# A change to a kernel

A Trainium2 kernel in raw Bass. Each change is traced through the code before it is run; then its result is given, and at the end why.

## The inputs

From the reference program:

~~~python
kernel_name = 'mk_conv_seq_d2_conv_nchw256_r4_748b8f'
~~~

The reference program's inputs, by name, type and shape:

~~~text
x: float32 [4, 64, 32, 32]
L0_conv_W_value: float32 [64, 64]
L0_conv_b_value: float32 [64]
L0_conv_W_off: float32 [64, 64]
L0_conv_b_off: float32 [64]
L0_conv_W_attn: float32 [64, 32]
L0_conv_b_attn: float32 [32]
L0_conv_W_out: float32 [64, 64]
L0_conv_b_out: float32 [64]
L1_conv_move0_bias: float32 [1, 64, 1, 1]
L1_conv_conv_w: float32 [64, 64, 3, 3]
L1_conv_bn_gamma: float32 [64]
L1_conv_bn_beta: float32 [64]
L1_conv_move1_bias: float32 [1, 64, 1, 1]
L1_conv_prelu_a: float32 [64]
L1_conv_move2_bias: float32 [1, 64, 1, 1]
~~~

## The kernel

This version passes the check below. Parts that the changes do not touch are left out, as marked.

~~~python
from contextlib import ExitStack
import numpy as np
import concourse.bass as bass
from concourse import mybir
F32 = mybir.dt.float32
BF16 = mybir.dt.bfloat16
I32 = mybir.dt.int32
ALU = mybir.AluOpType
ACT = mybir.ActivationFunctionType
AX = mybir.AxisListType
B, C, H, W = 4, 64, 32, 32
HEADS, POINTS = 8, 4
HD = C // HEADS
HP = HEADS * POINTS
NQ = H * W
PAIR = 2
G = B // PAIR
P = PAIR * C
YH = 2
RH = H // YH
HALF = RH * W
NCH = HALF // P
# ... lines 23 to 29 stand in the diff
VP = H + TAPS
HW = W // 2
SEG = HW + TAPS - 1
CP = W + 2
K = 3
BN_EPS = 1e-5
# ... lines 36 to 60 stand in the diff
c_avg = c_eye + P
c_dif = c_avg + P
NCONST = c_dif + P
def deformable_attention_then_binary_conv(nc, x, const, w_in, w_out, params, w_conv, w_abs, out):
    ctx = ExitStack()
    with ctx:
        def sb(name, shape, dt=F32):
            return ctx.enter_context(nc.sbuf_tensor(name, shape, dt))
        def sem(name):
            return ctx.enter_context(nc.semaphore(name))
        xs = sb("xs", [P, G, NQ])
        cst = sb("cst", [P, NCONST])
        win = sb("win", [P, 3 * PAIR * HP + P])
        wp = win[:, 0:3 * PAIR * HP].rearrange("p (k n) -> p k n", k=3)
        wv = win[:, 3 * PAIR * HP:]
# ... lines 76 to 81 stand in the diff
        wcb = sb("wcb", [P, K * K, P], BF16)
        vpad = sb("vpad", [P, G, VP, 2, SEG])
# ... lines 84 to 105 stand in the diff
        flagi = sb("flagi", [1, 1], I32)
        x1 = sb("x1", [P, G, NQ])
        sg = sb("sg", [P, G, CP, CP], BF16)
# ... lines 109 to 115 stand in the diff
        zz, zr, zq, res = (share(2 * i, 2).rearrange("p (g n) -> p g n", g=G) for i in range(4))
        gxy = share(0, 2).rearrange("p (d n) -> p d n", d=2)
        gt = share(2, 2).rearrange("p (d n) -> p d n", d=2)
        gatt, gay, ga = share(4, 1), share(5, 1), share(6, 1)
        gacc = share(0, 2, sum2[:].rearrange("p m g n -> p (m g n)")).rearrange("p (g n) -> p g n", g=G)
        banks = [ctx.enter_context(nc.psum_tensor(f"banks{i}", [P, G, HALF], F32)) for i in range(4)]
        bank = [banks[i // 2][:, i % 2, :] for i in range(8)]
        ps_w = [banks[0], banks[1]]
        ps_out = [bank[4], bank[5]]
        ps_att = bank[6]
# ... lines 126 to 132 stand in the diff
        ps_gatt = [bank[0], bank[1]]
        ps_gw = [[bank[4], bank[5]], [bank[6], bank[7]]]
        ps_gout = [[bank[0], bank[1]], [bank[2], bank[3]]]
        s_x = [sem(f"x_in{yh}") for yh in range(YH)]
        s_cst = sem("const_in")
        s_win = sem("weights_in")
        s_prm = sem("params_in")
        s_late = sem("late_weights_in")
        s_zero = sem("memsets_done")
        s_top = sem("top_ones_set")
        s_off = sem("offsets_ready")
        s_log = sem("logits_ready")
# ... lines 145 to 154 stand in the diff
        s_sum = sem("sums_ready")
        s_rec = sem("recips_ready")
        s_prob = sem("probs_ready")
# ... lines 158 to 176 stand in the diff
        s_pre = sem("bn_constants")
        s_y = sem("conv_ready")
        s_bns = sem("bn_stats_done")
        s_mv = sem("bn_aggregated")
# ... lines 181 to 197 left out
        s_gx = sem("g_x1_ready")
        s_gs = sem("g_signs_ready")
        def chunk(t, g, yh):
            return t[:, g, yh * HALF:(yh + 1) * HALF]
# ... lines 202 to 204 left out
        def rows(ap):
            return ap.rearrange("p (y x) -> p y x", x=W)
        def along(ap, d):
            n = ap.shape[1]
            return ap.unsqueeze(1).to_broadcast([P, RH, n]) if d == 0 else ap.unsqueeze(2).to_broadcast([P, n, W])
# ... lines 210 to 213 left out
        def sel_of(g):
            return cst[:, c_sel + g * P:c_sel + (g + 1) * P]
# ... lines 216 to 218 left out
        def values_of(g, yh):
            y0 = yh * RH - TAP0
            r = vpad[:, g, y0:y0 + RH, 0, -TAP0:]
            return bass.AP(r.tensor, r.offset, [r.ap[0], [2 * SEG, RH], [SEG + TAP0, 2], [1, HW + 1]])
        def both_halves(ap):
            r = rows(ap)
            return bass.AP(r.tensor, r.offset, [r.ap[0], [W, RH], [HW - 1, 2], [1, HW + 1]])
# ... lines 226 to 259 stand in the diff
                sp.dma_start(chunk_of(out, g, yh), chunk(res, g, yh)).then_inc(s_done, 16)
# ... lines 261 to 269 stand in the diff
                          start=True, stop=False, skip_group_check=True)
            def logits(yh):
                for n in range(NCH):
                    for g in range(G):
                        at = n * P + g * C
                        q = yh * HALF + n * P
# ... lines 276 to 283 stand in the diff
                    mm = pe.transpose(ps_att[:, n * P:(n + 1) * P], prob[:, yh, n * P:(n + 1) * P], cst[:, c_eye:c_eye + P])
                mm.then_inc(s_att, 1)
            def spread(t):
                pe.wait_ge(s_ap if is_gpsimds(t) else s_a, own_index(t) + 1)
# ... lines 288 to 308 stand in the diff
                    mm = pe.matmul(ps_y[yh][g][:, first_row * W:last_row * W], wcb[:, ky * K + kx, :],
                                   sg[:, g, y0:y0 + last_row - first_row, kx:kx + W], start=(ky == 0 and kx == 0),
                                   stop=(ky == K - 1 and kx == K - 1 and last_row == RH), skip_group_check=True)
                return mm
            def convolve_above(g, ky):
                convolve_row(0, g, ky, 0, RH if ky < K - 1 else RH - 1)
            def convolve_rest(g):
                convolve_row(0, g, 2, RH - 1, RH).then_inc(s_y, 1)
                for ky in range(K):
                    mm = convolve_row(1, g, ky, 0, RH)
# ... lines 319 to 383 stand in the diff
                mm.then_inc(s_gt, 1)
                with pe.Fori(0, NQ) as key:
                    pe.wait_ge(s_ga, key + 1)
                    for g in range(G):
                        for yh in range(YH):
                            mm = pe.matmul(ps_gw[yh][g][:], sel_of(g), ga[:, yh * HALF:(yh + 1) * HALF],
                                           start=True, stop=True)
                    mm.then_inc(s_gw, 1)
# ... lines 392 to 398 stand in the diff
                    for ky in range(K):
                        convolve_above(g, ky)
            pe.end_ifs()
            pe.wait_ge(s_p, products_done(NT * YH - 1, G - 1))
            for g in range(G):
                pe.wait_ge(s_sg, 3 + g)
                convolve_rest(g)
            pe.wait_ge(s_mv, 1)
            pe.matmul(ps_pair[:, 0:2], cst[:, c_avg:c_avg + P], mv[:, 0:2], start=True, stop=True)
            pe.matmul(ps_pair[:, 2:3], cst[:, c_dif:c_dif + P], mv[:, 0:1], start=True, stop=True,
# ... lines 409 to 463 stand in the diff
            nc.scalar.activation(st[:, 5:6], prm[:, p_prelu:p_prelu + 1], ACT.Identity, scale=-1.0, bias=1.0).then_inc(s_pre, 1)
# ... lines 465 to 482 stand in the diff
            nc.scalar.activation(st[:, 8:9], st[:, 7:8], ACT.Sqrt).then_inc(s_sd, 1)
            nc.scalar.activation(st[:, 15:16], st[:, 9:10], ACT.Identity, scale=-1.0).then_inc(s_shift, 1)
            act.wait_ge(s_k, 1)
            act.wait_ge(s_shift, 1)
            nc.scalar.activation(st[:, 12:13], st[:, 15:16], ACT.Identity, scale=st[:, 10:11], bias=st[:, 4:5]).then_inc(s_shift, 1)
            act.wait_ge(s_shift, 2)
            nc.scalar.activation(st[:, 13:14], st[:, 12:13], ACT.Identity, scale=prm[:, p_prelu:p_prelu + 1],
                                 bias=prm[:, p_move2:p_move2 + 1]).then_inc(s_shift, 1)
            act.wait_ge(s_shift, 3)
            for n in range(G * YH):
                yh, g = divmod(n, G)
                act.wait_ge(s_z, n + 1)
                nc.scalar.activation(chunk(zr, g, yh), chunk(zz, g, yh), ACT.Relu, bias=st[:, 12:13]).then_inc(s_r, 1)
                if n not in GPSIMD_LINES:
                    nc.scalar.activation(chunk(zq, g, yh), chunk(zz, g, yh), ACT.Identity, bias=st[:, 13:14],
                                         scale=prm[:, p_prelu:p_prelu + 1]).then_inc(s_q, 1)
        @block.gpsimd
        def _(pool):
            pool.memset(ones[:], 1.0).then_inc(s_zero, 1)
# ... lines 502 to 542 stand in the diff
                pool.wait_ge(s_z, n + 1)
                pool.tensor_scalar(chunk(zq, g, yh), chunk(zz, g, yh), prm[:, p_prelu:p_prelu + 1], st[:, 13:14], ALU.mult,
# ... lines 545 to 556 stand in the diff
            def softmax_sub(yh):
                dve.wait_ge(s_max, yh + 1)
                nc.vector.tensor_tensor(grouped(lsub[:, yh, :]), grouped(ps_log[yh][:]), spread_points(lmax[:, yh, :]),
                                        ALU.subtract).then_inc(s_sub, 1)
            def softmax_sum(yh):
                dve.wait_ge(s_exp, yh + 1)
                nc.vector.tensor_reduce(lsum[:, yh, :], grouped(ex[:, yh, :]), AX.X, ALU.add).then_inc(s_sum, 1)
            def softmax_recip(yh):
                dve.wait_ge(s_sum, yh + 1)
                nc.vector.reciprocal(lrec[:, yh, :], lsum[:, yh, :]).then_inc(s_rec, 1)
            def softmax_scale():
                dve.wait_ge(s_rec, 1)
                nc.vector.tensor_tensor(grouped(prob[:, 0, :]), grouped(ex[:, 0, :]), spread_points(lrec[:, 0, :]),
# ... lines 570 to 663 stand in the diff
                dve.wait_ge(s_gt, 1)
                for yh in range(YH):
                    nc.vector.tensor_copy(gatt[:, yh * HALF:(yh + 1) * HALF], ps_gatt[yh][:]).then_inc(s_gd, 1)
                    for d in range(2):
                        at = cst[:, c_abs:c_abs + W] if d == 0 else cst[:, c_abs + yh * RH:c_abs + (yh + 1) * RH]
                        nc.vector.tensor_tensor(rows(gxy[:, d, yh * HALF:(yh + 1) * HALF]), rows(u[:, d, yh, :]), along(at, d),
                                                ALU.add).then_inc(s_gd, 1)
                nc.vector.memset(gacc[:].rearrange("p g n -> p (g n)"), 0.0).then_inc(s_gd, 1)
                def general_hat(axis, key, times, into, base, done):
                    dve.wait_ge(s_gd, base)
                    nc.vector.tensor_scalar(gt[:, 0, :], gxy[:, axis, :], cst[:, bass.ds(c_neg + key, 1)], 1.0, ALU.add,
                                            ALU.add).then_inc(s_gd, 1)
                    dve.wait_ge(s_gd, base + 1)
                    nc.vector.tensor_scalar(gt[:, 1, :], gt[:, 0, :], -1.0, 2.0, ALU.mult, ALU.add).then_inc(s_gd, 1)
# ... lines 678 to 680 left out
                    nc.vector.scalar_tensor_tensor(out=into, in0=gt[:, 0, :], scalar=0.0, in1=times, op0=ALU.max,
                                                   op1=ALU.mult).then_inc(done, 1)
                SETUP, PER_Y, PER_X = 7, 4, 3 + G * YH
                with dve.Fori(0, H) as key_y:
                    at_y = SETUP + key_y * (PER_Y + PER_X * W)
                    general_hat(1, key_y, gatt, gay, at_y, s_gd)
                    for half in range(2):
                        with dve.Fori(0, HW) as key_x:
                            at_x = at_y + PER_Y + PER_X * HW * half + PER_X * key_x
                            general_hat(0, half * HW + key_x, gay, ga, at_x, s_ga)
                            dve.wait_ge(s_gw, W * key_y + half * HW + 1 + key_x)
                            for g in range(G):
                                first = (2 * -TAP0) * SEG + -TAP0 + half * (SEG - 1)
                                value = vpad[:, g].rearrange("p y a x -> p (y a x)")[
                                    :, bass.ds(key_y * (2 * SEG) + key_x + first, 1)]
                                for yh in range(YH):
                                    nc.vector.scalar_tensor_tensor(out=chunk(gacc, g, yh), in0=ps_gw[yh][g][:], scalar=value,
                                                                   in1=chunk(gacc, g, yh), op0=ALU.mult,
                                                                   op1=ALU.add).then_inc(s_gd, 1)
# ... lines 700 to 731 left out
            def scaled(n):
# ... lines 733 to 735 left out
                nc.vector.scalar_tensor_tensor(out=chunk(zz, g, yh), in0=ps_y[yh][g][:], scalar=st[:, 10:11], in1=chunk(x1, g, yh),
                                               op0=ALU.mult, op1=ALU.add).then_inc(s_z, 1)
            def prelu(n):
                yh, g = divmod(n, G)
                dve.wait_ge(s_r, n + 1)
                if n in GPSIMD_LINES:
                    dve.wait_ge(s_l, GPSIMD_LINES.index(n) + 1)
                else:
                    dve.wait_ge(s_q, n + 1 - len(GPSIMD_LINES))
                nc.vector.scalar_tensor_tensor(out=chunk(res, g, yh), in0=chunk(zr, g, yh), scalar=st[:, 5:6], in1=chunk(zq, g, yh),
                                               op0=ALU.mult, op1=ALU.add).then_inc(s_res, 1)
# ... lines 747 to 754 left out
def kernel(**inputs):
    import concourse.bacc as _bacc
    from concourse.bass_utils import run_bass_kernel_spmd as _run
    def get(name):
        return np.ascontiguousarray(inputs[name])
# ... lines 760 to 767 left out
    params = [get(n).reshape(C) for n in ("L0_conv_b_value", "L0_conv_b_out", "L1_conv_move0_bias", "L1_conv_bn_gamma",
                                          "L1_conv_bn_beta", "L1_conv_move1_bias", "L1_conv_prelu_a", "L1_conv_move2_bias")]
    arrays = {
        "x": get("x"),
        "const": constants(),
# ... lines 773 to 779 stand in the diff
    arrays = {n + "_dram": np.ascontiguousarray(v) for n, v in arrays.items()}
    nc = _bacc.Bacc("TRN2", target_bir_lowering=False, num_devices=1)
    args = [nc.dram_tensor(n, v.shape, F32, kind="ExternalInput").ap() for n, v in arrays.items()]
    args.append(nc.dram_tensor("out_dram", (B, C, H, W), F32, kind="ExternalOutput").ap())
# ... lines 784 to 786 left out
~~~

## The check

Each version is built for the chip and then run in the instruction-level simulator with its race detector on. The run must end, and the outputs must be finite and agree with the reference within bounds. A version can fail by a data race, a semaphore race, a deadlock, NaN or inf, wrong values, a read of memory that it has not written, or a refusal by the build. The simulator fills memory that was never written with NaN and refuses most reads of bytes that still belong to an earlier tile.

## Change 1, to the kernel above

~~~diff
--- before.py
+++ after.py
@@ -23,7 +23,9 @@
 TAPS = 4
 NT = TAPS * TAPS
 TAP0 = -2
-NPAIR = NT
+ROWS = YH * TAPS
+SUMMED = range(ROWS - 1)
+DVE_COLUMNS = [2] + [1] * (ROWS - 1)
 GPSIMD_LINES = (0, 1)
 ORDER = (1, 0, 2, 3)
 HATS = [(yh, k) for yh in range(YH) for k in ORDER]
@@ -36,25 +38,38 @@
 p_bv, p_bo, p_move0, p_gamma, p_beta, p_move1, p_prelu, p_move2 = range(8)
 p_off = 8
 p_att = p_off + 2
-NPRM = p_att + HP
+p_pos = p_att + HP
+NPRM = p_pos + W
 def constants():
     j = np.arange(W)
     second = (j >= W // 2).astype(np.float64)
-    pos = np.linspace(0.0, 1.0, W) * W - 0.5 - j - second
     sel = np.zeros((P, G, P), np.float32)
     for g in range(G):
         for i in range(PAIR):
             for h in range(HEADS):
                 row = g * C + i * HP + h * POINTS
-                sel[row:row + POINTS, g, i * C + h * HD:i * C + (h + 1) * HD] = 1.0
+                at = (i ^ g) * C + h * HD
+                sel[row:row + POINTS, g, at:at + HD] = 1.0
     eye = np.eye(C)
     avg = np.block([[eye, eye], [eye, eye]]) * 0.5
     diff = np.block([[eye, -eye], [-eye, eye]]) * 0.5
-    rows = [pos, j + second, -j, [-(TAP0 + k) for k in range(TAPS)], [0.5, -1.5]]
+    rows = [j + second, -j, [-(TAP0 + k) for k in range(TAPS)], [0.5, -1.5]]
     rows = np.tile(np.concatenate(rows)[None], (P, 1))
     return np.concatenate([rows, sel.reshape(P, G * P), np.eye(P), avg, diff], 1).astype(np.float32)
-c_pos, c_abs, c_neg = 0, W, 2 * W
-c_tap = 3 * W
+def bf16_of(v):
+    bits = np.asarray(v, np.float32).view(np.uint32)
+    return (bits & np.uint32(0xFFFF0000)).view(np.float32)
+def positions_in_parts():
+    j = np.arange(W)
+    left = (np.linspace(0.0, 1.0, W) * W - 0.5 - j - (j >= W // 2)).astype(np.float32)
+    parts = np.zeros((P, W), np.float32)
+    for n in range(3):
+        parts[n] = bf16_of(left)
+        left = left - parts[n]
+    assert not left.any()
+    return parts
+c_abs, c_neg = 0, W
+c_tap = 2 * W
 c_mid = c_tap + TAPS
 c_sel = c_mid + 2
 c_eye = c_sel + G * P
@@ -76,6 +91,8 @@
         wo = sb("wo", [P, P])
         ones = sb("ones", [P, P])
         top_ones = sb("top_ones", [P, P])
+        ones_b = sb("ones_b", [P, P], BF16)
+        pos_b = sb("pos_b", [P, W], BF16)
         prm = sb("prm", [P, NPRM])
         wcf = sb("wcf", [P, K * K * C])
         wab = sb("wab", [P, K * K * C])
@@ -84,22 +101,22 @@
         u = sb("u", [P, 2, YH, HALF])
         tab = sb("tab", [P, 2, 2, HALF])
         hat = sb("hat", [P, YH, 2, TAPS, HALF])
-        atts = sb("atts", [P, HALF])
-        ayp = sb("ayp", [P, HALF])
+        RY = 2
+        ays = sb("ays", [P, RY, HALF])
         lsub = sb("lsub", [P, YH, HALF])
         ex = sb("ex", [P, YH, HALF])
         prob = sb("prob", [P, YH, HALF])
         lmax = sb("lmax", [P, YH, HALF // POINTS])
         lsum = sb("lsum", [P, YH, HALF // POINTS])
         lrec = sb("lrec", [P, YH, HALF // POINTS])
-        RA, RAP = 4, 2
+        RA, RAP = 3, 4
         a = sb("a", [P, RA, HALF])
         ap = sb("ap", [P, RAP, HALF])
         PR = 8
         prod = sb("prod", [P, PR, G, HALF])
-        NS = 4
+        NS = 2
         sum2 = sb("sum2", [P, NS, G, HALF])
-        over = sb("over", [P, 2 * YH])
+        over_sum = sb("over", [P, 2 * YH])
         overt = sb("overt", [P, 2, HALF])
         overs = sb("overs", [P, 2, HALF])
         flag = sb("flag", [1, 2])
@@ -109,7 +126,7 @@
         wabs = sb("wabs", [P, K * K * C])
         bns = sb("bns", [P, G * YH, 6])
         mv = sb("mv", [P, 2])
-        st = sb("st", [P, 16])
+        st = sb("st", [P, 17])
         spare = prod[:].rearrange("p r g n -> p (r g n)")
         def share(i, n, of=spare):
             return of[:, i * NQ:(i + n) * NQ]
@@ -126,7 +143,7 @@
         ps_ay = bank[7]
         ps_y = [[bank[6], bank[7]], [bank[0], bank[1]]]
         ps_v = [[bank[0], bank[1]], [bank[5], bank[4]]]
-        ps_off = [[bank[4], bank[5]], [bank[5], bank[4]]]
+        ps_off = [[bank[5], bank[4]], [bank[4], bank[5]]]
         ps_log = [bank[7], bank[4]]
         ps_flag = bank[6]
         ps_pair = bank[4]
@@ -145,10 +162,10 @@
         s_v = sem("values_ready")
         s_vp = sem("upper_values_stored")
         s_vlow = sem("lower_values_stored")
+        s_pos = sem("position_parts_ready")
         s_u = sem("positions_ready")
         s_abs = sem("abs_ready")
         s_hat = sem("hats_ready")
-        s_attc = sem("turned_probs_copied")
         s_exp = sem("exp_ready")
         s_max = sem("max_ready")
         s_sub = sem("sub_ready")
@@ -158,19 +175,21 @@
         s_att = sem("probs_turned")
         s_ay = sem("ay_ready")
         s_a = sem("tap_weights_ready")
-        s_ayp = sem("gpsimd_ay_ready")
+        s_ayc = sem("ay_copied")
         s_ap = sem("gpsimd_tap_weights_ready")
         s_w = sem("spread_ready")
         s_p = sem("products_ready")
         s_s2 = sem("pair_sums_ready")
-        s_acc = sem("pair_sums_projected")
+        s_acc = sem("units_projected")
         s_ov1 = sem("over_abs")
         s_ov = sem("over_ready")
-        s_last = sem("last_pair_sums_ready")
         s_fps = sem("flag_summed")
         s_f1 = sem("flag_steps")
         s_flag = sem("flag_ready")
-        s_x1 = sem("x1_ready")
+        s_mo = sem("sign_bias_ready")
+        s_wo = sem("output_weights_in")
+        s_x1 = sem("upper_x1_ready")
+        s_x1low = sem("lower_x1_ready")
         s_sg = sem("signs_ready")
         s_wc = sem("conv_weights_ready")
         s_wab = sem("abs_weights_ready")
@@ -226,34 +245,45 @@
         def by_half_row(ap):
             return ap.rearrange("p g (n x) -> p g n x", x=HW)
         def tap_of(t):
-            yh, s = divmod(t, NT)
-            if is_gpsimds(t):
-                return yh, 0, ORDER[s // TAPS]
-            return yh, 1 + (s - s // TAPS) // TAPS, ORDER[(s - s // TAPS) % TAPS]
+            n, column = divmod(t, TAPS)
+            yh, row = divmod(n, TAPS)
+            return yh, ORDER[row], ORDER[column]
         def is_gpsimds(t):
-            return t % TAPS == TAPS - 1
+            return t % TAPS >= DVE_COLUMNS[t // TAPS]
         def own_index(t):
-            return t // TAPS if is_gpsimds(t) else t - t // TAPS
-        def tap_at(i):
-            return i + i // (TAPS - 1)
+            return sum(is_gpsimds(k) == is_gpsimds(t) for k in range(t))
+        def taps_of(gpsimd):
+            return [t for t in range(NT * YH) if is_gpsimds(t) == gpsimd]
         def weights_at(t):
             return ap[:, own_index(t) % RAP, :] if is_gpsimds(t) else a[:, own_index(t) % RA, :]
         def wait_for_hat(engine, yh, k):
             engine.wait_ge(s_hat, HATS.index((yh, k)) + 1)
         def products_done(t, g):
-            n = NT * YH - 2
-            return t + 1 if t < n else n + 2 * (t - n) + g + 1
+            return t + 1 + (g if t == NT * YH - 1 else 0)
+        def units_of(n):
+            first = TAPS * n
+            if n in SUMMED:
+                return [("tap", first + 2), ("tap", first + 3), ("sum", n)]
+            return [("tap", t) for t in range(first, first + TAPS)]
+        UNITS = [unit for n in range(ROWS) for unit in units_of(n)]
+        UPPER_UNITS = sum(len(units_of(n)) for n in range(TAPS))
+        def units_done(unit, g=G - 1):
+            at = UNITS.index(unit)
+            return at + 1 + (g if at == len(UNITS) - 1 else 0)
+        def quadrant(i, g):
+            return slice(i * C, (i + 1) * C), slice((i ^ g) * C, (i ^ g) * C + C)
         block = ctx.enter_context(nc.Block())
         @block.sync
         def _(sp):
             sp.dma_start(prm[:], params).then_inc(s_prm, 16)
             sp.dma_start(chunk(xs, 1, 0), chunk_of(x, 1, 0)).then_inc(s_x[0], 16)
-            sp.dma_start(cst[:], const).then_inc(s_cst, 16)
+            sp.dma_start(cst[:, 0:c_avg], const[:, 0:c_avg]).then_inc(s_cst, 16)
             for g in range(G):
                 sp.dma_start(chunk(xs, g, 1), chunk_of(x, g, 1)).then_inc(s_x[1], 16)
-            sp.dma_start(wo[:], w_out).then_inc(s_late, 16)
+            sp.dma_start(wo[:], w_out).then_inc(s_wo, 16)
             sp.dma_start(wcf[:], w_conv).then_inc(s_late, 16)
             sp.dma_start(wab[:], w_abs).then_inc(s_late, 16)
+            sp.dma_start(cst[:, c_avg:], const[:, c_avg:]).then_inc(s_late, 16)
             for n in range(G * YH):
                 yh, g = divmod(n, G)
                 sp.wait_ge(s_res, n + 1)
@@ -261,9 +291,13 @@
             sp.wait_ge(s_done, 16 * G * YH)
         @block.tensor
         def _(pe):
+            def base_positions(yh, d):
+                at = pos_b[:, 0:W] if d == 0 else pos_b[:, yh * RH:(yh + 1) * RH]
+                pe.matmul(ps_off[yh][d][:], ones_b[:], along(at, d), start=True, stop=False, skip_group_check=True)
             def offsets(yh, d):
                 for g in range(G):
-                    mm = pe.matmul(ps_off[yh][d][g * C:(g + 1) * C, :], wp[:, d, :], chunk(xs, g, yh), start=True, stop=True)
+                    mm = pe.matmul(ps_off[yh][d][g * C:(g + 1) * C, :], wp[:, d, :], chunk(xs, g, yh), start=False, stop=True,
+                                   skip_group_check=True)
                 mm.then_inc(s_off, 1)
             def logits_bias(yh):
                 pe.matmul(ps_log[yh][:], top_ones[:], prm[:, p_att:p_att + HP].unsqueeze(1).to_broadcast([P, HALF // HP, HP]),
@@ -276,8 +310,12 @@
                         mm = pe.matmul(ps_log[yh][:, at:at + C], xs[:, g, q:q + P], wp[:, 2, :], start=False,
                                        stop=(n == NCH - 1 and g == G - 1), skip_group_check=True)
                 mm.then_inc(s_log, 1)
-            def values(yh, g):
-                pe.matmul(ps_v[yh][g][:], wv, chunk(xs, g, yh), start=True, stop=True).then_inc(s_v, 1)
+            def values(yh):
+                for g in range(G):
+                    for i in range(PAIR):
+                        rows_in, rows_out = quadrant(i, g)
+                        mm = pe.matmul(ps_v[yh][g][rows_out], wv[rows_in, rows_in], chunk(xs, g, yh)[rows_in], start=True, stop=True)
+                mm.then_inc(s_v, 1)
             def turn(yh):
                 pe.wait_ge(s_prob, yh + 1)
                 for n in range(NCH):
@@ -288,21 +326,44 @@
                 if t >= 2:
                     pe.wait_ge(s_p, products_done(t - 2, G - 1))
                 for g in range(G):
-                    rows_of_g = slice(g * C, (g + 1) * C)
-                    mm = pe.matmul(ps_w[t % 2][:, g, :], sel_of(g)[rows_of_g], weights_at(t)[rows_of_g], start=True, stop=True)
+                    rows_in = slice(g * C, (g + 1) * C)
+                    for i in range(PAIR):
+                        rows_out = slice(i * C, (i + 1) * C)
+                        mm = pe.matmul(ps_w[t % 2][rows_out, g, :], sel_of(g)[rows_in, rows_out], weights_at(t)[rows_in],
+                                       start=True, stop=True)
                 mm.then_inc(s_w, 1)
-            def project(n, g):
-                if n == 0 and g == 0:
-                    pe.wait_ge(s_late, 48)
+            def carry_x(yh):
+                if yh == 0:
                     pe.wait_ge(s_vlow, 2)
-                if n == NPAIR // 2:
-                    pe.wait_ge(s_x1, g + 1)
-                if n < NPAIR - 1:
+                else:
+                    pe.wait_ge(s_x1, 2)
+                for g in range(G):
+                    for i in range(PAIR):
+                        rows_of_i = slice(i * C, (i + 1) * C)
+                        pe.matmul(ps_out[g][rows_of_i], cst[rows_of_i, c_eye + i * C:c_eye + (i + 1) * C],
+                                  chunk(xs, g, yh)[rows_of_i], start=True, stop=False, skip_group_check=True)
+            def project_image(source, g, last):
+                for i in range(PAIR):
+                    rows_in, rows_out = quadrant(i, g)
+                    mm = pe.matmul(ps_out[g][rows_out], wo[rows_in, rows_in], source[rows_in, g, :], start=False, stop=last,
+                                   skip_group_check=True)
+                return mm
+            def project(unit):
+                kind, n = unit
+                if unit == UNITS[0]:
+                    pe.wait_ge(s_wo, 16)
+                last = unit in (UNITS[UPPER_UNITS - 1], UNITS[-1])
+                if kind == "sum":
                     pe.wait_ge(s_s2, n + 1)
+                    source = sum2[:, n % NS]
                 else:
-                    pe.wait_ge(s_last, g + 1)
-                pe.matmul(ps_out[g], wo[:], sum2[:, n % NS, g, :], start=(n % (NPAIR // 2) == 0),
-                          stop=(n % (NPAIR // 2) == NPAIR // 2 - 1)).then_inc(s_acc, 1)
+                    pe.wait_ge(s_p, products_done(n, 0))
+                    source = prod[:, n % PR]
+                mm = project_image(source, 0, last)
+                if unit == UNITS[-1]:
+                    mm.then_inc(s_acc, 1)
+                    pe.wait_ge(s_p, products_done(n, 1))
+                project_image(source, 1, last).then_inc(s_acc, 1)
             def convolve_row(yh, g, ky, first_row, last_row):
                 for kx in range(K):
                     y0 = yh * RH + first_row + ky
@@ -319,65 +380,68 @@
                 mm.then_inc(s_y, 1)
             pe.wait_ge(s_zero, 1)
             for n in range(3):
-                pe.matmul(bank[5][:, 0:2 * P], ones[:], ones[:].unsqueeze(1).to_broadcast([P, 2, P]), start=True, stop=True)
+                pe.matmul(bank[6][:, 0:2 * P], ones[:], ones[:].unsqueeze(1).to_broadcast([P, 2, P]), start=True, stop=True)
             pe.wait_ge(s_top, 2)
             pe.wait_ge(s_prm, 16)
             logits_bias(0)
+            pe.wait_ge(s_top, 3)
+            pe.wait_ge(s_pos, 1)
+            for d in range(2):
+                base_positions(0, d)
             pe.wait_ge(s_win, 16)
             pe.wait_ge(s_x[0], 32)
             logits(0)
             offsets(0, 0)
             offsets(0, 1)
-            for g in range(G):
-                values(0, g)
+            values(0)
             pe.wait_ge(s_x[1], 32)
-            pe.wait_ge(s_u, 1)
+            pe.wait_ge(s_u, 2)
             logits_bias(1)
             logits(1)
             pe.wait_ge(s_cst, 16)
             turn(0)
-            pe.wait_ge(s_u, 2)
-            offsets(1, 0)
+            base_positions(1, 1)
+            offsets(1, 1)
             for t in range(NT * YH):
+                spread(t)
                 if t == 0:
-                    pe.wait_ge(s_vp, 2)
-                spread(t)
-                if t == 2:
                     pe.wait_ge(s_sub, 2)
-                    offsets(1, 1)
+                    base_positions(1, 0)
+                    offsets(1, 0)
                 if t == 3:
-                    pe.wait_ge(s_u, 3)
-                    values(1, 0)
-                if t == 4:
                     pe.wait_ge(s_u, 4)
-                    values(1, 1)
-                if 5 <= t <= 20:
-                    project(*divmod(t - 5, G))
-                if t == 11:
-                    pe.wait_ge(s_ay, TAPS - 1)
-                    pe.wait_ge(s_attc, 1)
+                    values(1)
+                if t == TAPS:
+                    carry_x(0)
+                if t == NT + 3:
+                    carry_x(1)
+                n, column = divmod(t, TAPS)
+                if n and column < 3:
+                    project(units_of(n - 1)[column])
+                if t == 2 * TAPS + 1:
+                    pe.wait_ge(s_ay, TAPS)
                     turn(1)
-                if t in (21, 22):
-                    project(NPAIR // 2, t - 21)
-                if t >= 22:
-                    project(*divmod(t - 4, G))
                 if t == 28:
                     pe.wait_ge(s_ov, 4)
-                    pe.wait_ge(s_ay, 2 * (TAPS - 1))
-                    pe.matmul(ps_flag[0:1, 0:4], ones[:, 0:1], over[:], start=True, stop=True).then_inc(s_fps, 1)
-            for n in (NPAIR - 2, NPAIR - 1):
-                for g in range(G):
-                    project(n, g)
+                    pe.wait_ge(s_ay, ROWS)
+                    pe.matmul(ps_flag[0:1, 0:4], ones[:, 0:1], over_sum[:], start=True, stop=True).then_inc(s_fps, 1)
+                if t >= NT * YH - 2:
+                    project(("tap", t - 2))
+            project(UNITS[-2])
             pe.wait_ge(s_f1, 1)
             pe.wait_ge(s_wc, 2)
             pe.wait_ge(s_sg, 2)
+            pe.wait_ge(s_zero, 4)
+            convolve_above(0, 0)
+            project(UNITS[-1])
             for g in range(G):
                 for ky in range(K):
-                    convolve_above(g, ky)
+                    if (g, ky) != (0, 0):
+                        convolve_above(g, ky)
             pe.wait_ge(s_flag, 1)
             beyond = pe.value_load(flagi[0:1, 0:1], min_val=0, max_val=1)
             with pe.If(beyond > 0):
-                pe.wait_ge(s_x1, 4)
+                pe.wait_ge(s_x1low, 2)
                 for n in range(2 * NCH):
                     mm = pe.transpose(ps_gatt[n // NCH][:, (n % NCH) * P:(n % NCH + 1) * P],
                                       prob[:, n // NCH, (n % NCH) * P:(n % NCH + 1) * P], cst[:, c_eye:c_eye + P])
@@ -392,7 +456,10 @@
                 pe.wait_ge(s_gc, 1)
                 for yh in range(YH):
                     for g in range(G):
-                        mm = pe.matmul(ps_gout[yh][g][:], wo[:], chunk(gacc, g, yh), start=True, stop=True)
+                        for i in range(PAIR):
+                            rows_in, rows_out = quadrant(i, g)
+                            mm = pe.matmul(ps_gout[yh][g][rows_out], wo[rows_in, rows_in], chunk(gacc, g, yh)[rows_in],
+                                           start=True, stop=True)
                 mm.then_inc(s_go, 1)
                 pe.wait_ge(s_gs, 4)
                 for g in range(G):
@@ -409,55 +476,90 @@
                       skip_group_check=True).then_inc(s_pair, 1)
         @block.scalar
         def _(act):
+            act.dma_start(win[:], w_in).then_inc(s_win, 16)
             act.dma_start(chunk(xs, 0, 0), chunk_of(x, 0, 0)).then_inc(s_x[0], 16)
-            act.dma_start(win[:], w_in).then_inc(s_win, 16)
+            def positions(yh, d, count):
+                act.wait_ge(s_off, count)
+                nc.scalar.activation(u[:, d, yh, :], ps_off[yh][d][:], ACT.Identity, bias=prm[:, p_off + d:p_off + d + 1]).then_inc(s_u, 1)
             def distances(n):
                 yh, k = HATS[n]
                 act.wait_ge(s_u, 2 * yh + 2)
                 if n >= 2:
                     act.wait_ge(s_hat, n - 1)
                 nc.scalar.activation(tab[:, n % 2], u[:, :, yh, :], ACT.Abs, bias=cst[:, c_tap + k:c_tap + k + 1]).then_inc(s_abs, 1)
-            def hats(first, last):
-                distances(first)
-                for n in range(first, last):
-                    if n + 1 < last:
-                        distances(n + 1)
-                    yh, k = HATS[n]
-                    act.wait_ge(s_abs, n + 1)
-                    nc.scalar.activation(hat[:, yh, :, k, :], tab[:, n % 2], ACT.Relu, bias=1.0, scale=-1.0).then_inc(s_hat, 1)
-            act.wait_ge(s_sub, 1)
-            nc.scalar.activation(ex[:, 0, :], lsub[:, 0, :], ACT.Exp).then_inc(s_exp, 1)
-            act.wait_ge(s_cst, 16)
-            hats(0, 2)
-            act.wait_ge(s_ay, 1)
-            nc.scalar.activation(atts[:], ps_att[:], ACT.Identity).then_inc(s_attc, 1)
-            hats(2, 4)
-            act.wait_ge(s_sub, 2)
-            nc.scalar.activation(ex[:, 1, :], lsub[:, 1, :], ACT.Exp).then_inc(s_exp, 1)
-            act.wait_ge(s_prm, 16)
-            act.wait_ge(s_zero, 2)
-            for g in range(G):
-                act.wait_ge(s_v, G + g + 1)
-                nc.scalar.activation(values_of(g, 1), both_halves(ps_v[1][g][:]), ACT.Identity,
-                                     bias=prm[:, p_bv:p_bv + 1]).then_inc(s_vlow, 1)
-            hats(4, 8)
-            for n in range(2 * YH):
+            def hats(n):
+                yh, k = HATS[n]
+                act.wait_ge(s_abs, n + 1)
+                nc.scalar.activation(hat[:, yh, :, k, :], tab[:, n % 2], ACT.Relu, bias=1.0, scale=-1.0).then_inc(s_hat, 1)
+            def copy_ay(n):
+                act.wait_ge(s_a, sum(DVE_COLUMNS[:n + 1]))
+                if n >= RY:
+                    act.wait_ge(s_ap, sum(TAPS - c for c in DVE_COLUMNS[:n - RY + 1]))
+                nc.scalar.activation(ays[:, n % RY, :], ps_ay[:], ACT.Identity).then_inc(s_ayc, 1)
+            def over(n):
                 yh, d = divmod(n, 2)
                 if n >= 2:
                     act.wait_ge(s_ov, n - 1)
                 nc.scalar.activation(overt[:, n % 2, :], u[:, d, yh, :], ACT.Abs, bias=cst[:, c_mid:c_mid + 1]).then_inc(s_ov1, 1)
                 act.wait_ge(s_ov1, n + 1)
                 nc.scalar.activation(overs[:, n % 2, :], overt[:, n % 2, :], ACT.Relu, bias=cst[:, c_mid + 1:c_mid + 2],
-                                     accum_out=over[:, n:n + 1]).then_inc(s_ov, 1)
-            act.wait_ge(s_att, 2)
-            act.wait_ge(s_ayp, 1)
-            nc.scalar.activation(atts[:], ps_att[:], ACT.Identity).then_inc(s_attc, 1)
+                                     accum_out=over_sum[:, n:n + 1]).then_inc(s_ov, 1)
+            act.wait_ge(s_sub, 1)
+            nc.scalar.activation(ex[:, 0, :], lsub[:, 0, :], ACT.Exp).then_inc(s_exp, 1)
+            act.wait_ge(s_prm, 16)
+            positions(0, 0, 1)
+            positions(0, 1, 2)
+            act.wait_ge(s_cst, 16)
+            distances(0)
+            hats(0)
+            distances(1)
+            distances(2)
+            hats(1)
+            distances(3)
+            hats(2)
+            copy_ay(0)
+            hats(3)
+            copy_ay(1)
+            positions(1, 1, 3)
+            positions(1, 0, 4)
+            act.wait_ge(s_sub, 2)
+            nc.scalar.activation(ex[:, 1, :], lsub[:, 1, :], ACT.Exp).then_inc(s_exp, 1)
+            act.wait_ge(s_zero, 2)
+            act.wait_ge(s_v, 2)
+            for g in range(G):
+                nc.scalar.activation(values_of(g, 1), both_halves(ps_v[1][g][:]), ACT.Identity,
+                                     bias=prm[:, p_bv:p_bv + 1]).then_inc(s_vlow, 1)
+            copy_ay(2)
+            distances(4)
+            hats(4)
+            distances(5)
+            distances(6)
+            hats(5)
+            copy_ay(3)
+            distances(7)
+            hats(6)
+            hats(7)
+            copy_ay(4)
+            for n in range(2 * YH):
+                over(n)
+            copy_ay(5)
+            nc.scalar.activation(st[:, 16:17], prm[:, p_bo:p_bo + 1], ACT.Identity, bias=prm[:, p_move0:p_move0 + 1]).then_inc(s_mo, 1)
+            for g in range(G):
+                act.wait_ge(s_acc, UPPER_UNITS)
+                nc.scalar.activation(chunk(x1, g, 0), ps_out[g][:], ACT.Identity, bias=prm[:, p_bo:p_bo + 1]).then_inc(s_x1, 1)
+            act.wait_ge(s_zero, 4)
+            def sign(g, yh, of, bias, done):
+                nc.scalar.activation(sg[:, g, 1 + yh * RH:1 + (yh + 1) * RH, 1:1 + W], rows(of), ACT.Sign, bias=bias).then_inc(done, 1)
+            for g in range(G):
+                act.wait_ge(s_x1, g + 1)
+                sign(g, 0, chunk(x1, g, 0), prm[:, p_move0:p_move0 + 1], s_sg)
+            copy_ay(6)
             act.wait_ge(s_late, 48)
-            act.wait_ge(s_zero, 3)
             for i in range(PAIR):
                 at = slice(i * C, (i + 1) * C)
                 nc.scalar.activation(wcb[at, :, at], wcf[at, :].rearrange("p (k c) -> p k c", k=K * K), ACT.Sign).then_inc(s_wc, 1)
             nc.scalar.activation(wabs[:], wab[:], ACT.Abs, accum_out=st[:, 0:1]).then_inc(s_wab, 1)
+            copy_ay(7)
             act.wait_ge(s_wab, 1)
             nc.scalar.activation(st[:, 1:2], st[:, 0:1], ACT.Identity, scale=1.0 / (K * K * C)).then_inc(s_pre, 1)
             nc.scalar.activation(st[:, 4:5], prm[:, p_beta:p_beta + 1], ACT.Identity, bias=prm[:, p_move1:p_move1 + 1]).then_inc(s_pre, 1)
@@ -465,18 +567,17 @@
             act.wait_ge(s_pre, 1)
             nc.scalar.activation(st[:, 2:3], st[:, 1:2], ACT.Identity, scale=st[:, 1:2]).then_inc(s_pre, 1)
             nc.scalar.activation(st[:, 3:4], prm[:, p_gamma:p_gamma + 1], ACT.Identity, scale=st[:, 1:2]).then_inc(s_pre, 1)
-            act.wait_ge(s_zero, 4)
-            def signs(wait_on, done):
-                for n in range(G * YH):
-                    yh, g = divmod(n, G)
-                    act.wait_ge(wait_on, n + 1)
-                    nc.scalar.activation(sg[:, g, 1 + yh * RH:1 + (yh + 1) * RH, 1:1 + W], rows(chunk(x1, g, yh)), ACT.Sign,
-                                         bias=prm[:, p_move0:p_move0 + 1]).then_inc(done, 1)
-            signs(s_x1, s_sg)
+            act.wait_ge(s_mo, 1)
+            for g in range(G):
+                act.wait_ge(s_acc, units_done(UNITS[-1], g))
+                sign(g, 1, ps_out[g][:], st[:, 16:17], s_sg)
             act.wait_ge(s_flag, 1)
             beyond = act.value_load(flagi[0:1, 0:1], min_val=0, max_val=1)
             with act.If(beyond > 0):
-                signs(s_gx, s_gs)
+                for n in range(G * YH):
+                    yh, g = divmod(n, G)
+                    act.wait_ge(s_gx, n + 1)
+                    sign(g, yh, chunk(x1, g, yh), prm[:, p_move0:p_move0 + 1], s_gs)
             act.end_ifs()
             nc.scalar.activation(st[:, 14:15], ones[:, 0:1], ACT.Sqrt)
             act.wait_ge(s_st, 3)
@@ -502,41 +603,31 @@
             pool.memset(vpad[:].rearrange("p g y a x -> p (g y a x)"), 0.0).then_inc(s_zero, 1)
             pool.memset(wcb[:].rearrange("p k c -> p (k c)"), 0.0).then_inc(s_zero, 1)
             pool.memset(sg[:].rearrange("p g y x -> p (g y x)"), 0.0).then_inc(s_zero, 1)
-            def first_row(yh):
-                pool.wait_ge(s_attc, yh + 1)
-                wait_for_hat(pool, yh, 0)
-                if yh:
-                    pool.wait_ge(s_ap, TAPS * yh)
-                pool.tensor_tensor(ayp[:], atts[:], hat[:, yh, 1, 0, :], ALU.mult).then_inc(s_ayp, 1)
-            def first_row_weight(j):
-                yh, n = divmod(j, TAPS)
-                kx = ORDER[n]
-                pool.wait_ge(s_ayp, yh + 1)
+            def weight(t):
+                yh, ky, kx = tap_of(t)
+                j = own_index(t)
+                pool.wait_ge(s_ayc, t // TAPS + 1)
                 wait_for_hat(pool, yh, kx)
                 if j >= RAP:
-                    pool.wait_ge(s_w, tap_of_gpsimd(j - RAP) + 1)
-                pool.tensor_tensor(ap[:, j % RAP, :], ayp[:], hat[:, yh, 0, kx, :], ALU.mult).then_inc(s_ap, 1)
-            def tap_of_gpsimd(j):
-                return TAPS * j + TAPS - 1
+                    pool.wait_ge(s_w, taps_of(True)[j - RAP] + 1)
+                pool.tensor_tensor(ap[:, j % RAP, :], ays[:, t // TAPS % RY, :], hat[:, yh, 0, kx, :], ALU.mult).then_inc(s_ap, 1)
             def pair_sum(n):
-                pool.wait_ge(s_p, products_done(2 * n + 1, G - 1))
+                t = TAPS * n
+                pool.wait_ge(s_p, products_done(t + 1, G - 1))
                 if n >= NS:
-                    pool.wait_ge(s_acc, G * (n - NS + 1))
-                pool.tensor_tensor(sum2[:, n % NS], prod[:, 2 * n % PR], prod[:, (2 * n + 1) % PR], ALU.add).then_inc(s_s2, 1)
-            first_row(0)
-            first_row_weight(0)
-            first_row_weight(1)
-            for n in range(NPAIR - 1):
+                    pool.wait_ge(s_acc, units_done(("sum", n - NS)))
+                pool.tensor_tensor(sum2[:, n % NS], prod[:, t % PR], prod[:, (t + 1) % PR], ALU.add).then_inc(s_s2, 1)
+            weight(2)
+            weight(3)
+            for n in range(ROWS - 1):
+                weight(TAPS * (n + 1) + 1)
                 pair_sum(n)
-                if n == 2:
+                weight(TAPS * (n + 1) + 2)
+                weight(TAPS * (n + 1) + 3)
+                if n == 0:
                     pool.wait_ge(s_rec, 2)
                     pool.tensor_tensor(grouped(prob[:, 1, :]), grouped(ex[:, 1, :]), spread_points(lrec[:, 1, :]),
                                        ALU.mult).then_inc(s_prob, 1)
-                if n == NPAIR // 2 - 2:
-                    first_row(1)
-                    first_row_weight(TAPS)
-                if n % 2 and n < NPAIR - 3 and (n + 3) // 2 != TAPS:
-                    first_row_weight((n + 3) // 2)
             pool.wait_ge(s_shift, 3)
             for n in GPSIMD_LINES:
                 yh, g = divmod(n, G)
@@ -545,12 +636,6 @@
                                    ALU.add).then_inc(s_l, 1)
         @block.vector
         def _(dve):
-            def positions(yh, d):
-                dve.wait_ge(s_off, 2 * yh + d + 1)
-                at = cst[:, c_pos:c_pos + W] if d == 0 else cst[:, c_pos + yh * RH:c_pos + (yh + 1) * RH]
-                nc.vector.scalar_tensor_tensor(out=rows(u[:, d, yh, :]), in0=rows(ps_off[yh][d][:]),
-                                               scalar=prm[:, p_off + d:p_off + d + 1], in1=along(at, d), op0=ALU.add,
-                                               op1=ALU.add).then_inc(s_u, 1)
             def softmax_max(yh):
                 dve.wait_ge(s_log, yh + 1)
                 nc.vector.tensor_reduce(lmax[:, yh, :], grouped(ps_log[yh][:]), AX.X, ALU.max).then_inc(s_max, 1)
@@ -570,94 +655,80 @@
                                         ALU.mult).then_inc(s_prob, 1)
             def store_upper_values():
                 dve.wait_ge(s_zero, 2)
+                dve.wait_ge(s_v, 1)
                 for g in range(G):
-                    dve.wait_ge(s_v, g + 1)
                     nc.vector.tensor_scalar(values_of(g, 0), both_halves(ps_v[0][g][:]), prm[:, p_bv:p_bv + 1], None,
                                             ALU.add).then_inc(s_vp, 1)
             def attend(n):
-                yh, row = divmod(n, TAPS - 1)
+                yh, row = divmod(n, TAPS)
                 dve.wait_ge(s_att, yh + 1)
                 if n:
-                    dve.wait_ge(s_attc, 1 if yh == 0 else 2)
-                    dve.wait_ge(s_a, TAPS * n)
-                wait_for_hat(dve, yh, 1 + row)
-                nc.vector.tensor_tensor(ps_ay[:], ps_att[:], hat[:, yh, 1, 1 + row, :], ALU.mult).then_inc(s_ay, 1)
+                    dve.wait_ge(s_ayc, n)
+                wait_for_hat(dve, yh, ORDER[row])
+                nc.vector.tensor_tensor(ps_ay[:], ps_att[:], hat[:, yh, 1, ORDER[row], :], ALU.mult).then_inc(s_ay, 1)
             def weight(t):
-                if is_gpsimds(t):
-                    return
                 yh, ky, kx = tap_of(t)
                 i = own_index(t)
-                if i % TAPS == 0:
-                    attend(i // TAPS)
-                dve.wait_ge(s_ay, i // TAPS + 1)
+                dve.wait_ge(s_ay, t // TAPS + 1)
                 wait_for_hat(dve, yh, kx)
                 if i >= RA:
-                    dve.wait_ge(s_w, tap_at(i - RA) + 1)
+                    dve.wait_ge(s_w, taps_of(False)[i - RA] + 1)
                 nc.vector.tensor_tensor(a[:, i % RA, :], ps_ay[:], hat[:, yh, 0, kx, :], ALU.mult).then_inc(s_a, 1)
             def product(t):
                 yh, ky, kx = tap_of(t)
                 if yh == 0 and ky == TAPS - 1:
                     dve.wait_ge(s_vlow, 2)
                 if t >= PR:
-                    dve.wait_ge(s_s2, (t - PR) // 2 + 1)
+                    old = t - PR
+                    if old // TAPS in SUMMED and old % TAPS < 2:
+                        dve.wait_ge(s_s2, old // TAPS + 1)
+                    else:
+                        dve.wait_ge(s_acc, units_done(("tap", old)))
                 dve.wait_ge(s_w, t + 1)
                 both = slice(0, G)
-                for g in ([both] if t < NT * YH - 2 else [slice(g, g + 1) for g in range(G)]):
+                for g in ([both] if t < NT * YH - 1 else [slice(g, g + 1) for g in range(G)]):
                     nc.vector.tensor_tensor(by_half_row(prod[:, t % PR, g, :]), by_half_row(ps_w[t % 2][:, g, :]),
                                             v_window(g, yh, ky, kx), ALU.mult).then_inc(s_p, 1)
             def residual_of(yh, g, of, done):
                 nc.vector.scalar_tensor_tensor(out=chunk(x1, g, yh), in0=of[:], scalar=prm[:, p_bo:p_bo + 1],
                                                in1=chunk(xs, g, yh), op0=ALU.add, op1=ALU.add).then_inc(done, 1)
-            def residual(yh):
-                for g in range(G):
-                    dve.wait_ge(s_acc, NPAIR * (yh + 1) - G + g + 1)
-                    residual_of(yh, g, ps_out[g], s_x1)
-            def last_pair():
-                dve.wait_ge(s_acc, G * (NPAIR - NS))
-                for g in range(G):
-                    t = NT * YH - 2
-                    dve.wait_ge(s_p, products_done(t + 1, g))
-                    nc.vector.tensor_tensor(sum2[:, (NPAIR - 1) % NS, g, :], prod[:, t % PR, g, :], prod[:, (t + 1) % PR, g, :],
-                                            ALU.add).then_inc(s_last, 1)
             nc.vector.memset(top_ones[:], 0.0).then_inc(s_top, 1)
             dve.wait_ge(s_top, 1)
             nc.vector.memset(top_ones[0:1, :], 1.0).then_inc(s_top, 1)
+            nc.vector.memset(ones_b[:], 1.0).then_inc(s_top, 1)
+            dve.wait_ge(s_prm, 16)
+            nc.vector.tensor_copy(pos_b[:], prm[:, p_pos:p_pos + W]).then_inc(s_pos, 1)
             softmax_max(0)
             softmax_sub(0)
-            dve.wait_ge(s_cst, 16)
-            dve.wait_ge(s_prm, 16)
-            positions(0, 0)
-            positions(0, 1)
             softmax_sum(0)
             softmax_recip(0)
             softmax_scale()
             store_upper_values()
+            attend(0)
             weight(0)
+            softmax_max(1)
             weight(1)
-            softmax_max(1)
             for t in range(NT * YH):
-                if t + 2 < NT * YH:
-                    weight(t + 2)
                 product(t)
-                if t == 0:
-                    softmax_sub(1)
-                if t == 1:
-                    positions(1, 0)
-                if t == 2:
-                    positions(1, 1)
-                if t == 4:
+                n, column = divmod(t, TAPS)
+                if column == 0 and n + 1 < ROWS:
+                    if n == 0:
+                        softmax_sub(1)
+                    attend(n + 1)
+                if column == 1 and n + 1 < ROWS:
+                    weight(TAPS * (n + 1))
+                if t == 5:
                     softmax_sum(1)
-                if t == 5:
+                if t == 6:
                     softmax_recip(1)
-                if t == 20:
-                    residual(0)
                 if t == NT * YH - 2:
                     dve.wait_ge(s_fps, 1)
                     nc.vector.reduce_sum(flag[:, 0:1], ps_flag[0:1, 0:4], AX.X).then_inc(s_f1, 1)
-            last_pair()
             dve.wait_ge(s_f1, 1)
             nc.vector.tensor_scalar(flagi[:], flag[:, 0:1], 0.0, None, ALU.is_gt).then_inc(s_flag, 1)
-            residual(1)
+            for g in range(G):
+                dve.wait_ge(s_sg, G + g + 1)
+                nc.vector.tensor_scalar(chunk(x1, g, 1), ps_out[g][:], prm[:, p_bo:p_bo + 1], None, ALU.add).then_inc(s_x1low, 1)
             dve.wait_ge(s_flag, 1)
             beyond = dve.value_load(flagi[0:1, 0:1], min_val=0, max_val=1)
             with dve.If(beyond > 0):
@@ -773,7 +844,7 @@
         "w_in": np.concatenate([w_proj.reshape(P, -1), blocks(get("L0_conv_W_value"))], 1),
         "w_out": blocks(get("L0_conv_W_out")),
         "params": np.concatenate([np.tile(np.stack(params, 1), (PAIR, 1)), np.tile(get("L0_conv_b_off").reshape(HP, 2), (B, 1)),
-                                  np.tile(get("L0_conv_b_attn").reshape(1, HP), (P, 1))], 1),
+                                  np.tile(get("L0_conv_b_attn").reshape(1, HP), (P, 1)), positions_in_parts()], 1),
         "w_conv": np.tile(conv_w.transpose(1, 2, 3, 0).reshape(C, K * K * C), (PAIR, 1)),
         "w_abs": np.tile(conv_w.reshape(C, C * K * K), (PAIR, 1)),
     }
~~~

### Trace

1. The diff in order.
- Constants: `ROWS` = 8, `SUMMED` = rows 0..6, `DVE_COLUMNS` = [2,1,...,1]. `c_pos` goes, three position parts enter `prm`, and `sel` swaps halves for g=1.
- Buffers: `ones_b`, `pos_b` and `ays` are new. `RA` 3, `RAP` 4, `NS` 2, `st` 17 columns.
- Banks: `ps_off` is [[5,4],[4,5]], and the warm-up moves to bank 6.
- Semaphores: `s_pos`, `s_ayc`, `s_mo`, `s_wo`, `s_x1low` are added; `s_attc`, `s_ayp`, `s_last` are removed.
- Helpers: tap maps, `UNITS`, `quadrant`.
- Sync: `const` is split, with `c_avg` onward on `s_late`; `wo` is on `s_wo`.
- PE: positions are put in PSUM, K=64 quadrant matmuls, `carry_x`, and projection of units straight from `prod`.
- ACT: `positions`, `copy_ay`, upper x1, signs read from PSUM.
- Pool: weights of two or three columns, one pair sum per row.
- DVE: attends every row, residual removed, lower x1 written last.

2. Positions. `parts[n] = bf16_of(left)` truncates to 8 significant bits, so three parts hold the 24 bits of an fp32 value and the assert holds. `prm` is 8+2+32+32 columns, equal to `NPRM`. PE waits `s_top` 3 and `s_pos` 1; `ones_b` times rows 0..2 sums the parts. `start=True` covers all 128 partitions, and `offsets` adds with `start=False`, so the written bits are set. ACT adds the bias, and `s_u` counts 1..4 in the order (0,0),(0,1),(1,1),(1,0), matching `s_off` 1..4.

3. Banks 4 and 5 early. `logits_bias(1)` writes bank 4 after `s_u` 2, so ACT has read it. `base_positions(1, 1)` writes bank 5 under the same wait. `base_positions(1, 0)` writes bank 4 after `s_sub` 2, which follows both DVE reads. `values(1)` writes banks 5 and 4 after `s_u` 4, and `carry_x(0)` follows `s_vlow` 2. All closed.

4. Does the swap stay consistent? `sel` sends image i of g to half i^g; `values` writes `ps_v[yh][g][rows_out]` with the same i^g, so products match. `project_image` reads half i (image i^g) and writes half i^g, the image's own place, where `carry_x` put x unswapped. The general path uses the same `sel_of` and `quadrant`. Closed.

5. First trips. DVE runs `attend(0)`, `weight(0)`, `softmax_max(1)`, `weight(1)`, `product(0)`, `softmax_sub(1)`, `attend(1)`. PE does `spread(0)` before waiting on `s_sub` 2, so product 0 can run. `attend(1)` needs `s_ayc` 1; `copy_ay(0)` needs `s_a` 2 and stands after `hats(2)`, whose waits are on earlier ACT work. `weight(4)` has own index 2, below RA. `copy_ay(1)` waits `s_a` 3, then `positions(1,...)` run; PE waits for `s_u` 4 only after `spread(3)`. No cycle.

6. Rings. GPSIMD taps are 2,3,5,6,7,9,...; j=4 (t=7) waits `s_w` 3, the reader of slot 0. `copy_ay(2)` waits `s_ap` 2, both readers of row 0. `weight(12)` has own index 4 and waits `s_w` 2, the reader of tap 1. `product(10)` reuses tap 2's slot and waits `s_acc` 1; `product(8)` waits `s_s2` 1. `pair_sum(2)` waits for sum 0, unit count 3, projected at t=6. Closed.

7. Middle trip. Row 3's units are projected at t=16,17,18, giving `s_acc` 12 = `UPPER_UNITS`. At t=19 `carry_x(1)` waits `s_x1` 2. ACT reaches x1 after `copy_ay(5)`, which needs `s_a` 7, `weight(20)`, issued after `product(17)`; PE has already spread 17. `s_ap` 11 is rows 0..3. `turn(1)` at t=9 needs `s_ay` 4, `attend(3)` after `product(8)`, and `s_prob` 2, which follows `softmax_recip(1)` at t=6. No cycle.

8. Last trips. There are 7*3+4 = 25 units. t=30 projects sum 6 then tap 28, t=31 tap 29, then `UNITS[-2]` is tap 30. The last unit gives counts 25 and 26, matching `units_done(UNITS[-1], g)`. Before it PE waits `s_wc` and `s_sg` 2; both need ACT only up to the weight signs, and `s_f1` follows product 30. `copy_ay(7)` follows them, but needs only `s_a` 9 and `s_ap` 17, rows 0..5. Closed.

9. Bank 7 at the end: `convolve_above(1, ...)` overwrites `ps_ay`, last read by `copy_ay(7)`. That gives `s_ayc` 8, pool's weight 29, then `s_ap` and `spread(29)` on PE. Ordered. Bank 6: `s_f1` covers the flag read.

10. The removed `pe.wait_ge(s_vp, 2)`. Does anything keep `spread(0)` off banks 0 and 1 while DVE reads `ps_v`, and `product(0)` off the new `vpad` bytes? `spread` waits `s_a` 1 from `weight(0)`, queued behind both stores with `attend(0)` between. The Trainium skill's PSUM page calls that queue strict FIFO, and its VectorE page says a held op starts only when the pipe is empty; the VectorE page warns that a read directly behind a write may be stale, and that an intervening op or a semaphore removes this. Here there are intervening ops, and a round trip through PE before `product(0)`. It closes if the detector credits this completion order.

11. Same question for the lower x1, written by DVE with only `s_x1low`, which PE awaits inside the `If`. `scaled` reads it much later, after the batch-norm work and PE's `s_pair`; bank 4's rewrite by `ps_pair` waits `s_mv`. Same reliance. Part of the lines between is left out.

12. PE row tiles. `carry_x` writes bank 5, partitions 0..63, from rows 0..63; the projection then writes them from rows 64..127. The skill's PSUM page says different row tiles hitting one bank and quadrant together collide, and it is software's task to keep them apart. The other g=1 carry matmul and the two g=0 projections lie between, but no wait for the carry does. The skill's tensor page has matmuls starting and finishing in program order; so values accumulate correctly, and a model that runs PE serially sees no conflict. A residual risk.

13. Late data. `wo` has its own `s_wo` 16. `cst[:, c_avg:]` arrives under `s_late` 48, waited by ACT before `s_wc`, which PE waits for. `cst[:, 0:c_avg]` includes the identity. `wcb` and `sg` are zeroed before ACT's `s_zero` 4.

14. Aliases. `gacc` needs 2*1024 floats; `sum2` holds 2*2*512 = 2048, an exact fit. `zz` over `prod` follows PE's last reads through `s_acc` 26, ACT's sign and `s_sg` 4. `ps_gw` on banks 4..7 follows `s_x1low` 2. The space change is a net decrease: sum2 -8 KiB, a/ap +2 KiB, small tiles under 1 KiB.

15. Values. The residual is now x inside PSUM plus `p_bo`; the lower half's sign uses `p_bo`+`p_move0` from `st[:, 16:17]`, awaited by `s_mo`. Only rounding order changes.

16. Weighing: no cycle, unwritten read or wrong count was found. The riskiest new access is `spread(0)` over banks 0 and 1 without `s_vp`; it is closed by `pe.wait_ge(s_ap if is_gpsimds(t) else s_a, own_index(t) + 1)` behind VectorE's in-order queue. The forecast is a pass, with a data race the main alternative.

Verdict before the run: it passes the check (chance of passing: 77 in 100).

### Result

The version failed with a data race.

~~~text
PsumBankConflict: PSUM bank conflict (core 0): PE WRITE(banks2) and the earlier PE WRITE(banks2) both use PSUM bank 5, partitions 64-95, and nothing orders them: the earlier instruction is PE instruction #69 and engine PE is only synchronized with PE instructions through #61. PSUM collision: two Tensor Engine matmuls from different row tiles (stationary operands at SBUF partitions 64 and 0, tiling mode 64x64) write the same PSUM bank quadrant (partitions 64-127 and 64-127) without ordering. The PE array runs different row tiles of one tiling mode concurrently; on trn2 this is NRT error 1004 (PSUM_COLLISION) at 4 or more fp32 columns per matmul and silently wrong sums at 1-2 columns.
Prior Instruction I-162 :  PE Matmult out=[dt.float32@banks2_set+66048:[[1024, 64], [1, 512]]] in=[dt.float32@xs_set+132096:[[2048, 64], [1, 512]], dt.float32@cst_set+45830:[[710, 64], [1, 64]]] start_tensor_calc=True stop_tensor_calc=False tile_size=(64, 64) tile_position=(64, 64) 
Current Instruction I-167 :  PE Matmult out=[dt.float32@banks2_set+66048:[[1024, 64], [1, 512]]] in=[dt.float32@prod_set+2560:[[8192, 64], [1, 512]], dt.float32@wo_set:[[128, 64], [1, 64]]] start_tensor_calc=False stop_tensor_calc=False tile_size=(64, 64) tile_position=(0, 64) 
~~~

## Trying a fix

Step 12 found the hazard, on partitions 0..63; here I-162, `carry_x` at tile (64, 64), and I-167, the projection at (0, 64), write bank 5, partitions 64-127. PE is synchronized only through #61, and the carry is #69. A semaphore after each carry, awaited before projecting, covers both `carry_x` calls.

~~~diff
--- before.py
+++ after.py
@@ -191,4 +191,5 @@
         s_x1 = sem("upper_x1_ready")
         s_x1low = sem("lower_x1_ready")
+        s_carry = sem("x_carried")
         s_sg = sem("signs_ready")
         s_wc = sem("conv_weights_ready")
@@ -341,6 +342,8 @@
                     for i in range(PAIR):
                         rows_of_i = slice(i * C, (i + 1) * C)
-                        pe.matmul(ps_out[g][rows_of_i], cst[rows_of_i, c_eye + i * C:c_eye + (i + 1) * C],
-                                  chunk(xs, g, yh)[rows_of_i], start=True, stop=False, skip_group_check=True)
+                        mm = pe.matmul(ps_out[g][rows_of_i], cst[rows_of_i, c_eye + i * C:c_eye + (i + 1) * C],
+                                       chunk(xs, g, yh)[rows_of_i], start=True, stop=False, skip_group_check=True)
+                mm.then_inc(s_carry, 1)
+                pe.wait_ge(s_carry, yh + 1)
             def project_image(source, g, last):
                 for i in range(PAIR):
~~~

The last carry matmul raises `s_carry` on completion, to 1 and then 2, and PE waits for that count before any projection, so neither crossed row tile can overlap the carry. The wait depends only on matmuls already issued, so it adds no cycle. `values(1)` and `carry_x(1)` already stand apart through `s_vlow` and `s_x1`. The remaining risk is a later race that this early failure hid, such as around the lower x1 in left-out lines. Chance of passing: 83 in 100.

The patched version passed the check.

The pass confirms that ordering each carry before the projection is enough for the check; the patched version was not run on a chip. The patch cures the fault with a real completion wait. It gives up some overlap: the g=0 projections, which keep the carry's row tile, wait too, and so does `spread(20)` after `carry_x(1)`. No run tested the wait after the second carry alone.

## Why change 1 failed

The deciding rule is in the message and on the Trainium skill's PSUM page: different row tiles may not write one bank quadrant at once, and software must order them. Before the change every projection used `wo[:]` over all 128 rows, and x was added by VectorE in `residual_of`, so no two row tiles met in these banks.

On a chip the hazard class is real (error 1004), but whether this pair overlaps is unsettled: a g=0 projection on the same tile as the carry lies between.

The trace in hindsight. Step 12 met the hazard, kept it as a residual risk, and set it aside with "a model that runs PE serially sees no conflict". That the checker runs PE serially was assumed. The PSUM page it cited leaves the ordering of row tiles to software, so matmul program order alone could not close the step, and its "so values accumulate correctly" does not follow.

It also took the pair on partitions 0..63 and missed the nearer one on 64..127, where only the two g=0 projections intervene. For its own pair it omitted one more matmul, the g=1, i=0 projection. Setting `rows_of_i` against `quadrant(i, 1)` shows both pairs; following `s_wo` 16 and the first unit's `s_p` 3 back to what raises them shows that neither depends on the carry.

The second carry likely had the same gap: between `carry_x(1)` at t=19 and the first unit of the lower half at t=20, only `spread(20)` and its waits intervene. No run tested that place alone. Step 16 then left the residual risk of step 12 out of its ranking. The orderings questioned in steps 10 and 11 also stand in the patched version, so the check did not object to them there.

To carry over. When matmuls of one tiling mode that use fewer than the 128 rows of the array write one PSUM bank, accumulating or not, list the stationary and output start partitions of each; where the row tile changes on the same quadrant, look for a wait or an explicit drain that proves the earlier matmul complete, since queue order does not suffice.
